# A change to a kernel

A Trainium2 kernel in raw Bass for eight cores. Each change is traced through the code before it is run; then its result is given, and at the end why.

## The inputs

From the reference program:

~~~python
kernel_name = 'mk_seq_postln_d2_jaxref_r8_5086c0'
~~~

The reference program's inputs, by name, type and shape, before any split over the cores:

~~~text
L0_attn_x: float32 [16, 256, 128]
L0_attn_log_A: float32 [128, 32]
L0_attn_B_w: float32 [32, 128]
L0_attn_B_b: float32 [32]
L0_attn_C_w: float32 [32, 128]
L0_attn_C_b: float32 [32]
L0_attn_D_skip: float32 [128]
L0_attn_dt_w: float32 [128, 128]
L0_attn_dt_b: float32 [128]
L0_ffn_w_freq_real: float32 [128, 128]
L0_ffn_w_freq_imag: float32 [128, 128]
L0_ffn_bias: float32 [128]
L1_attn_xk: float32 [4, 128, 128]
L1_attn_xv: float32 [4, 128, 128]
L1_attn_time_decay: float32 [128, 1]
L1_attn_time_first: float32 [128, 1]
L1_attn_time_mix_k: float32 [1, 1, 128]
L1_attn_time_mix_v: float32 [1, 1, 128]
L1_attn_time_mix_r: float32 [1, 1, 128]
L1_attn_Wk: float32 [128, 128]
L1_attn_Wv: float32 [128, 128]
L1_attn_Wr: float32 [128, 128]
L1_attn_Wo: float32 [128, 128]
L1_ffn_w_gate: float32 [352, 128]
L1_ffn_w_up: float32 [352, 128]
L1_ffn_w_down: float32 [128, 352]
~~~

## The kernel

This version passes the check below. Parts that the changes do not touch are left out, as marked.

~~~python
from contextlib import ExitStack
import numpy as np
import concourse.bass as bass
# ... lines 4 to 10 stand in the diff
CORES = 8
P = 128
BATCH, SEQ = 16, 256
NSEQ = BATCH // CORES
T = NSEQ * SEQ
NT = T // P
TPS = SEQ // P
NST = 32
DL = P // NST
NG = P // DL
QD = P // 32
FF = 352
FCH = [(0, 128), (128, 128), (256, 96)]
NFT = len(FCH)
QB = 16
WGU = 2 * NFT * P
# ... lines 27 to 40 stand in the diff
F_ID4 = F_DT + P
F_S0 = F_ID4 + 32
F_BC = F_S0 + QD * DL
F_X = F_BC + 2 * NST
F_RED = F_X + T
F_ID = F_RED + 60
F_END = F_ID + P
F_SECOND = F_X + SEQ
(W_FR, W_FI, W_COS, W_SIN, W_NSIN, W_K, W_V, W_R, W_O, W_CEN, W_G) = range(11)
NW = W_CEN + 1
# ... lines 51 to 55 left out
NI = len(ITEMS)
N0 = NI // NSEQ
BATCHES = [[i, i + 1] for i in range(0, NI, 2)]
BATCH_OF = [b for b, items in enumerate(BATCHES) for _ in items]
B0 = BATCH_OF[N0 - 1] + 1
# ... lines 61 to 68 left out
PREP_BANK = 7
UNITS = [(0, 0, TPS)] + [(1, t, 1) for t in range(TPS)]
NU = len(UNITS)
TILES_TO = [s * TPS + t0 + n for s, t0, n in UNITS]
UNIT_OF = [u for u, (_, _, n) in enumerate(UNITS) for _ in range(n)]
A_BANK, B_BANK = (7, 0, 2), (4, 1, 3)
V_BANK, V_COL = (Y_BANK[0], A_BANK[1], A_BANK[2]), (0, SEQ, SEQ)
G_BANK, UP_BANK = (7, 4, 0, 2), (5, 6, 1, 3)
def build(nc, first_in, mats, wq_in, out):
    with ExitStack() as ctx:
        def sb(name, shape, dt=F32):
            return ctx.enter_context(nc.sbuf_tensor(name, shape, dt))
        def sem(name):
            return ctx.enter_context(nc.semaphore(name))
        def sems(name, n=NU):
            return [sem(f"{name}{i}") for i in range(n)]
# ... lines 85 to 89 left out
        mat = sb("mat", [P, NW + 1, P])
        wq = sb("wq", [P, WQN])
# ... lines 92 to 96 left out
        nhalf = sb("nhalf", [P, TPS])
# ... lines 98 to 102 left out
        pq = sb("pq", [P, 2, P])
        mfftT = sb("mfftT", [P, P])
        mfftC = sb("mfftC", [P, P])
        cb_rep = sb("cb_rep", [P, P])
        woc = sb("woc", [P, P])
        wmix = sb("wmix", [P, 6, P])
        wgT = sb("wgT", [P, FF])
# ... lines 110 to 116 stand in the diff
        neg = sb("neg", [P, T])
        pos = sb("pos", [P, T])
        dtt = sb("dtt", [P, T])
        uu = sb("uu", [P, T])
        rest = sb("rest", [P, 2, T])
        part = sb("part", [P, 2, 3, T], BF16)
        du3 = sb("du3", [P, 2, QD, T], BF16)
# ... lines 124 to 131 left out
        squared = sb("squared", [P, 4, NSEQ, TPS, P])
        ss = both("ss", [P, 3, TPS])
        ve = both("ve", [P, 3, TPS])
        rstd = both("rstd", [P, 3, TPS])
        zc = both("zc", [P, TPS, P])
        x2 = both("x2", [P, TPS, P])
# ... lines 138 to 154 left out
        xam = both("xam", [P, SEQ // QB])
        xsc = both("xsc", [P, SEQ // QB])
        xri = both("xri", [P, SEQ // QB])
# ... lines 158 to 160 left out
        hg = tiles("hg", [P, FF])
        hv = tiles("hv", [P, FF])
        hn = tiles("hn", [P, FF])
        hgrid = tiles("hgrid", [P, FF], BF16)
        ham = tiles("ham", [P, FF // QB])
        hsc = tiles("hsc", [P, FF // QB])
        hri = tiles("hri", [P, FF // QB])
        hqT = tiles("hqT", [P, len(FCH) * P])
        ss4 = tiles("ss4", [P, 1])
        ve4 = tiles("ve4", [P, 1])
        rs4 = tiles("rs4", [P, 1])
        yo = tiles("yo", [P, P])
        bank = [ctx.enter_context(nc.psum_tensor(f"bank{i}", [P, T], F32)) for i in range(8)]
        s_first = sem("x0_vecs_dt_bc_loaded"); s_second = sem("x1_reduction_identity_loaded"); s_wq = sem("ffn_weights_loaded"); s_late = sem("late_mats_loaded")
        s_out = sem("out_stored")
# ... lines 176 to 181 stand in the diff
        hi_dt = sem("dt_parts_scalar"); hi_u = sem("u_parts_scalar")
        lo_dt = sem("dt_remainders"); lo_u = sem("u_remainders")
        moved = sem("parts_moved")
        dt_sp = sem("dt_spread"); u_sp = sem("u_spread"); decay_ok = sem("decay"); drive_ok = sem("drive")
        state_ok = sem("state"); read_g = sem("read_gpsimd"); read_v = sem("read_vector")
        red_ok = sem("batch_reduced")
        y_sb = sem("y_out"); l1_mm = sem("centred_product")
        sq1 = sem("norm1_squares"); rs1 = sem("norm1_rstd"); zc_ok = sem("fourier_rows")
        sq2 = sem("norm2_squares"); rs2 = sem("norm2_rstd"); x2_ok = sem("x2_rows")
        x2_tr = sem("x2_transposed"); x2T_ok = sem("x2_transposed_out")
        k_mm = sem("key_product"); v_mm = sem("value_product"); r_mm = sem("gate_product")
        k_min = sem("key_clamped"); kc_ok = sem("key_exp"); kce_ok = sem("key_first")
        kv_ok = sem("key_value"); kve_ok = sem("key_value_first"); sk_ok = sem("key_scan")
        skv_ok = sem("key_value_scan"); wk_ok = sem("denominator"); wkv_ok = sem("numerator")
        rec_ok = sem("denominator_inverse"); th_ok = sem("gate_tanh"); o1_ok = sem("gated_numerator")
        oT_ok = sem("time_mix"); z3_mm = sem("time_mix_rows")
        sq3 = sem("norm3_squares"); rs3 = sem("norm3_rstd"); x3_ok = sem("x3_rows")
        xq_v = sems("x_quant_vector"); xg_ok = sems("x_grid"); hgrid_ok = sems("h_grid", NT); xq_tr = sem("x_quant_transposed"); xqT_ok = sem("x_quant_out")
# ... lines 200 to 203 left out
        def blocks(a):
            return a.rearrange("p (b e) -> p b e", e=QB)
        def spread(s):
            return s.unsqueeze(2).to_broadcast([P, s.shape[1], QB])
# ... lines 208 to 211 left out
        def cols(u):
            _, t0, n = UNITS[u]
            return slice(t0 * P, (t0 + n) * P)
        def tiles_of(u):
            _, t0, n = UNITS[u]
            return range(t0, t0 + n)
        def seq_cols(s):
            return slice(s * SEQ, (s + 1) * SEQ)
# ... lines 220 to 224 left out
        def h_on_grid(t):
            return bank[UP_BANK[t]][:, 0:FF]
# ... lines 227 to 229 left out
        prepared = {}
        @block.sync
        def _(sp):
            sp.dma_start(first[:, 0:F_SECOND], first_in[:, 0:F_SECOND]).then_inc(s_first, 16)
            sp.dma_start(first[:, F_SECOND:], first_in[:, F_SECOND:]).then_inc(s_second, 16)
            sp.dma_start(wq[:, :], wq_in).then_inc(s_wq, 16)
            sp.dma_start(mat[:, W_FR:NW, :], mats[:, W_FR:NW, :]).then_inc(s_late, 16)
            for s in range(NSEQ):
                for j, (dt_done, u_done, n) in enumerate(((hi_dt, hi_u, 1), (hi_dt, hi_u, 2), (lo_dt, lo_u, 2))):
# ... lines 239 to 241 left out
                        sp.dma_start(du3[32 * j:32 * j + 32, :, q, seq_cols(s)],
                                     part[32 * q:32 * q + 32, :, j, seq_cols(s)]).then_inc(moved, 16)
            for t in range(NT):
                sp.wait_ge(yo_ok[t], 1)
                sp.dma_start(out[t * P:(t + 1) * P, :], yo[t][:, :]).then_inc(s_out, 16)
            sp.wait_ge(s_out, 16 * NT)
# ... lines 248 to 253 stand in the diff
                nc.gpsimd.memset(sk[s][:, 0:1], 0.0).then_inc(g_prep, 1)
                nc.gpsimd.memset(skv[s][:, 0:1], 0.0).then_inc(g_prep, 1)
            for a in av:
                nc.gpsimd.memset(seqs(a[:, :])[:, :, 0:1], 0.0).then_inc(g_prep, 1)
            pool.wait_ge(s_first, 16)
            nc.gpsimd.tensor_copy(bc_rep[:, :, :, :], w_bc.rearrange("p (a n) -> p a n", a=2).unsqueeze(2)
# ... lines 260 to 262 left out
            def lowest(s):
                c = seq_cols(s)
                for k, (hi, lo) in enumerate(((hi_dt, lo_dt), (hi_u, lo_u))):
                    pool.wait_ge(hi, 2 * s + 2)
                    pool.wait_ge(lo, 2 * s + 1)
                    nc.gpsimd.tensor_tensor(part[:, k, 2, c], rest[:, k, c], part[:, k, 1, c], ALU.subtract).then_inc(lo, 1)
            lowest(0)
            pool.wait_ge(c_ok, 1)
            def second_rest():
                c = seq_cols(1)
                for k, (whole, hi, lo) in enumerate(((dtt, hi_dt, lo_dt), (uu, hi_u, lo_u))):
                    pool.wait_ge(hi, 3)
                    nc.gpsimd.tensor_tensor(rest[:, k, c], whole[:, c], part[:, k, 0, c], ALU.subtract).then_inc(lo, 1)
            def second_dt_u():
# ... lines 277 to 279 left out
                nc.gpsimd.tensor_tensor(dtt[:, c], pos[:, c], neg[:, c], ALU.add).then_inc(dt_ok, 1)
                pool.wait_ge(dt_ok, 2)
                pool.wait_ge(s_second, 16)
                nc.gpsimd.tensor_tensor(uu[:, c], dtt[:, c], xt[:, c], ALU.mult).then_inc(u_ok, 1)
            def read(i):
                if i == N0:
# ... lines 286 to 289 left out
                nc.gpsimd.tensor_tensor(seqs(pp[i % NH][:, :]), seqs(hh[i % NH][:, :]), slots(crep, i),
                                        ALU.mult).then_inc(read_g, 1)
            def rsqrt(i, u, squares, done):
                s, t0, n = UNITS[u]
                w = slice(t0, t0 + n)
                pool.wait_ge(squares, TILES_TO[u])
                nc.gpsimd.tensor_scalar(ve[s][:, i, w], ss[s][:, i, w], 1.0 / P, LN_EPS, ALU.mult, ALU.add).then_inc(done, 1)
                pool.wait_ge(done, 2 * u + 1)
                nc.gpsimd.tensor_tensor(rstd[s][:, i, w], ve[s][:, i, w], nhalf[:, w], ALU.pow).then_inc(done, 1)
            def numerator(u):
# ... lines 300 to 302 left out
                nc.gpsimd.tensor_tensor(wkv[s][:, c], kve[s][:, c], skv[s][:, c], ALU.add).then_inc(wkv_ok, 1)
            def gated(u):
# ... lines 305 to 307 left out
                nc.gpsimd.tensor_tensor(o1[s][:, c], th[s][:, c], wkv[s][:, c], ALU.mult).then_inc(o1_ok, 1)
            def normalise_h(t):
                pool.wait_ge(h_v[t], 4)
                nc.gpsimd.tensor_tensor(blocks(hn[t][:, :]), blocks(hv[t][:, :]), spread(hri[t][:, :]),
                                        ALU.mult).then_inc(h_q[t], 1)
            def requantise_h(t):
# ... lines 314 to 324 stand in the diff
                nc.gpsimd.tensor_scalar(ve4[t][:, :], ss4[t][:, :], 1.0 / P, LN_EPS, ALU.mult, ALU.add).then_inc(rs4_ok[t], 1)
                pool.wait_ge(rs4_ok[t], 1)
                nc.gpsimd.tensor_tensor(rs4[t][:, :], ve4[t][:, :], nhalf[:, 0:1], ALU.pow).then_inc(rs4_ok[t], 1)
            for i in range(NI):
                if i not in VEC_READS:
                    read(i)
                if i == 3:
                    second_dt_u()
                if i == 5:
# ... lines 334 to 342 stand in the diff
                    rsqrt(1, 0, sq2, rs2)
            numerator(0)
            gated(0)
            rsqrt(0, 1, sq1, rs1)
            rsqrt(0, 2, sq1, rs1)
# ... lines 348 to 361 stand in the diff
            normalise_h(2)
            requantise_h(1)
            requantise_h(2)
            for t in range(NT):
                rsqrt4(t)
        @block.scalar
        def _(act):
            def step(ins, name):
                prepared[name] = len(prepared) + 1
                ins.then_inc(a_prep, 1)
# ... lines 372 to 374 left out
            def softplus(s):
                c = seq_cols(s)
                z = bank[PREP_BANK if s else Z_BANK][:, 0:SEQ]
                act.wait_ge(z_mm, s + 1)
                nc.scalar.activation(neg[:, c], z, ACT.Abs, bias=vec[:, V_DTB:V_DTB + 1]).then_inc(sp_abs, 1)
                act.wait_ge(sp_abs, 3 * s + 1)
                nc.scalar.activation(neg[:, c], neg[:, c], ACT.Exp, scale=-1.0).then_inc(sp_abs, 1)
                act.wait_ge(sp_abs, 3 * s + 2)
                nc.scalar.activation(neg[:, c], neg[:, c], ACT.Ln, bias=1.0).then_inc(sp_abs, 1)
            softplus(0)
            act.wait_ge(a_prep, prepared['minus A'])
            step(nc.scalar.activation(asc[:, :], asc[:, :], ACT.Copy, scale=-1.0), 'A')
            def decay(i):
# ... lines 388 to 391 left out
                for k, g in enumerate(ITEMS[i][0]):
                    ins = nc.scalar.activation(a[:, k, 1:SEQ], dt[:, k, 1:SEQ], ACT.Exp, scale=asc[:, g:g + 1])
                ins.then_inc(decay_ok, 1)
            def split_high(s):
                c = seq_cols(s)
                act.wait_ge(dt_ok, s + 1)
                nc.scalar.activation(part[:, 0, 0, c], dtt[:, c], ACT.Copy).then_inc(hi_dt, 1)
                act.wait_ge(u_ok, s + 1)
                nc.scalar.activation(part[:, 1, 0, c], uu[:, c], ACT.Copy).then_inc(hi_u, 1)
            def split_middle(s):
                c = seq_cols(s)
                act.wait_ge(lo_dt, 2 * s + 1)
                nc.scalar.activation(part[:, 0, 1, c], rest[:, 0, c], ACT.Copy).then_inc(hi_dt, 1)
                act.wait_ge(lo_u, 2 * s + 1)
                nc.scalar.activation(part[:, 1, 1, c], rest[:, 1, c], ACT.Copy).then_inc(hi_u, 1)
            def first_c():
                act.wait_ge(c_mm, 1)
                nc.scalar.activation(crep[:, seq_cols(0)], bank[C_BC][:, 0:SEQ], ACT.Identity,
                                     bias=vec[:, V_CB:V_CB + 1]).then_inc(c_ok, 1)
            def second_b_c():
                c = seq_cols(1)
                act.wait_ge(c_mm, 2)
                nc.scalar.activation(brep[:, c], bank[PREP_BANK][:, 0:SEQ], ACT.Identity,
                                     bias=vec[:, V_BB:V_BB + 1]).then_inc(b_ok, 1)
                nc.scalar.activation(crep[:, c], bank[PREP_BANK][:, SEQ:T], ACT.Identity,
                                     bias=vec[:, V_CB:V_CB + 1]).then_inc(c_ok, 1)
            def prep(g):
                if g == 1:
                    step(nc.scalar.activation(cst[:, C_D1:C_D1 + 1], vec[:, V_D:V_D + 1], ACT.Identity, bias=1.0), 'd plus 1')
                    act.wait_ge(s_second, 16)
                    act.wait_ge(a_prep, prepared['d plus 1'])
                    step(nc.scalar.activation(diag[:, :], ident, ACT.Copy, scale=cst[:, C_D1:C_D1 + 1]), 'diag')
                if g == 2:
                    step(nc.scalar.activation(cst[:, C_LAM0:C_LAM0 + 1], vec[:, V_DECAY:V_DECAY + 1], ACT.Exp), 'decay')
                    step(nc.scalar.activation(cst[:, C_FIRST:C_FIRST + 1], vec[:, V_FIRST:V_FIRST + 1], ACT.Exp), 'first')
                    step(nc.scalar.activation(cst[:, C_1MK:C_1MR + 1], vec[:, V_MK:V_MR + 1], ACT.Identity, scale=-1.0, bias=1.0), '1 - mix')
# ... lines 428 to 431 left out
                if g == 8:
                    act.wait_ge(a_prep, prepared['decay'])
                    step(nc.scalar.activation(cst[:, C_LAM:C_LAM + 1], cst[:, C_LAM0:C_LAM0 + 1], ACT.Exp, scale=-1.0), 'lam')
                    act.wait_ge(a_prep, prepared['lam'])
                    step(nc.scalar.activation(lam_row[:, :], zeros[:, :], ACT.Identity, bias=cst[:, C_LAM:C_LAM + 1]), 'lam row')
                    step(nc.scalar.activation(cst[:, C_EPS:C_EPS + 1], zeros[:, 0:1], ACT.Copy, bias=K_EPS), 'eps')
                    step(nc.scalar.activation(biasb[:, :], zeros[:, 0:P], ACT.Identity, bias=vec[:, V_BIAS:V_BIAS + 1]), 'bias')
                if g == 11:
                    act.wait_ge(p_prep, 1)
                    step(nc.scalar.activation(pq[:, :, :], bank[PREP_BANK][:, 0:2 * P].rearrange("p (a b) -> p a b", b=P),
                                              ACT.Copy, scale=1.0 / P), 'pq')
                if g == 13:
                    act.wait_ge(p_prep, 2)
                    step(nc.scalar.activation(mfftT[:, :], bank[PREP_BANK][:, 0:P], ACT.Copy), 'mfftT')
                if g == 15:
                    act.wait_ge(p_prep, 3)
                    step(nc.scalar.activation(mfftC[:, :], bank[PREP_BANK][:, 0:P], ACT.Copy), 'mfftC')
                if g == 17:
                    act.wait_ge(p_prep, 4)
                    step(nc.scalar.activation(mat[:, W_G, :], bank[PREP_BANK][:, 0:P], ACT.Copy), 'G')
                    step(nc.scalar.activation(cb_rep[:, :], bank[PREP_BANK][:, P:2 * P], ACT.Copy), 'cb')
                    step(nc.scalar.activation(woc[:, :], bank[PREP_BANK][:, 2 * P:3 * P], ACT.Copy, scale=0.5), 'woc')
                if 9 <= g < 12:
                    i = g - 9
                    if i == 0:
                        act.wait_ge(s_late, 16)
                    step(nc.scalar.activation(wmix[:, 2 * i, :], mat[:, W_K + i, :], ACT.Copy,
# ... lines 459 to 473 stand in the diff
                nc.scalar.activation(yT[s][:, c], bank[Y_BANK[s]][:, c], ACT.Copy).then_inc(y_sb, 1)
            def squares(i, u, src, done):
                s = UNITS[u][0]
                for k, t in enumerate(tiles_of(u)):
                    nc.scalar.activation(squared[:, i, s, t, :], src(k, t), ACT.Square,
                                         accum_out=ss[s][:, i, t:t + 1]).then_inc(done, 1)
            def squares1(u):
                act.wait_ge(l1_mm, u + 1)
                squares(0, u, lambda k, t: bank[A_BANK[u]][:, 2 * k * P:(2 * k + 1) * P], sq1)
            def squares2(u):
                act.wait_ge(zc_ok, TILES_TO[u])
                squares(1, u, lambda k, t: zc[UNITS[u][0]][:, t, :], sq2)
            def x2_rows(u):
                s = UNITS[u][0]
                act.wait_ge(rs2, 2 * u + 2)
                for t in tiles_of(u):
                    nc.scalar.activation(x2[s][:, t, :], zc[s][:, t, :], ACT.Copy, scale=rstd[s][:, 1, t:t + 1]).then_inc(x2_ok, 1)
            def x2_out(u):
                s, c = UNITS[u][0], cols(u)
                act.wait_ge(x2_tr, u + 1)
                nc.scalar.activation(x2T[s][:, c.start + 1:c.stop + 1], bank[A_BANK[u]][:, 0:c.stop - c.start],
                                     ACT.Copy).then_inc(x2T_ok, 1)
            def key(u):
# ... lines 497 to 500 left out
                nc.scalar.activation(kce[s][:, c], kc[s][:, c], ACT.Identity, bias=cst[:, C_EPS:C_EPS + 1],
                                     scale=cst[:, C_FIRST:C_FIRST + 1]).then_inc(kce_ok, 1)
            def gate(u):
                s, c = UNITS[u][0], cols(u)
                act.wait_ge(r_mm, u + 1)
                nc.scalar.activation(th[s][:, c], bank[B_BANK[u]][:, 0:c.stop - c.start], ACT.Tanh, scale=0.5).then_inc(th_ok, 1)
                act.wait_ge(th_ok, 2 * u + 1)
                nc.scalar.activation(th[s][:, c], th[s][:, c], ACT.Identity, bias=1.0).then_inc(th_ok, 1)
            def key_value_first(u):
                s, c = UNITS[u][0], cols(u)
                act.wait_ge(kv_ok, u + 1)
                nc.scalar.activation(kve[s][:, c], kv[s][:, c], ACT.Copy, scale=cst[:, C_FIRST:C_FIRST + 1]).then_inc(kve_ok, 1)
            def squares3(u):
                act.wait_ge(z3_mm, u + 1)
                squares(2, u, lambda k, t: tile(bank[A_BANK[u]][:, :], k), sq3)
            def x3_rows(u):
                s = UNITS[u][0]
                act.wait_ge(rs3, 2 * u + 2)
                for k, t in enumerate(tiles_of(u)):
                    nc.scalar.activation(tile(x3[s][:, :], t), tile(bank[A_BANK[u]][:, :], k), ACT.Copy,
                                         scale=rstd[s][:, 2, t:t + 1]).then_inc(x3_ok, 1)
            def x_grid(u):
                s, c = UNITS[u][0], cols(u)
                act.wait_ge(xq_v[u], 4)
                nc.scalar.activation(xg[s][:, c], x_quotient(u), ACT.Square, scale=SQ_SCALE).then_inc(xg_ok[u], 1)
            def h_grid(t):
                act.wait_ge(h_q[t], 1)
                nc.scalar.activation(hgrid[t][:, :], h_quotient(t), ACT.Square, scale=SQ_SCALE).then_inc(hgrid_ok[t], 1)
            def xq_out(u):
                s, c = UNITS[u][0], cols(u)
                act.wait_ge(xq_tr, u + 1)
                nc.scalar.activation(xqT[s][:, c], bank[B_BANK[u]][:, SEQ:SEQ + c.stop - c.start], ACT.Copy).then_inc(xqT_ok, 1)
            def silu(t):
                act.wait_ge(gu_mm[t], 1)
                nc.scalar.activation(hg[t][:, :], bank[G_BANK[t]][:, 0:FF], ACT.Silu).then_inc(hg_ok[t], 1)
            def h_out(t):
                act.wait_ge(h_tr[t], 1)
                nc.scalar.activation(hqT[t][:, 0:2 * P], bank[UP_BANK[t]][:, 0:2 * P], ACT.Copy).then_inc(hqT_ok[t], 1)
                nc.scalar.activation(hqT[t][0:96, 2 * P:3 * P], bank[UP_BANK[t]][0:96, 2 * P:3 * P], ACT.Copy).then_inc(hqT_ok[t], 1)
            def squares4(t):
                s, i = divmod(t, TPS)
                act.wait_ge(z4_mm[t], 1)
                nc.scalar.activation(squared[:, 3, s, i, :], bank[G_BANK[t]][:, 0:P], ACT.Square,
                                     accum_out=ss4[t][:, :]).then_inc(sq4[t], 1)
            def out_rows(t):
                act.wait_ge(rs4_ok[t], 2)
                nc.scalar.activation(yo[t][:, :], bank[G_BANK[t]][:, 0:P], ACT.Copy, scale=rs4[t][:, :]).then_inc(yo_ok[t], 1)
            split_high(0)
            act.wait_ge(a_prep, prepared['A'])
            for i in range(NI):
                decay(i)
                if i == 0:
                    split_middle(0)
                    first_c()
                if i == 7:
                    split_high(1)
                if i == 9:
                    split_middle(1)
# ... lines 559 to 564 stand in the diff
                    squares1(0)
                if i == N0 + 9:
                    squares2(0)
                if i == N0 + 10:
                    x2_rows(0)
            x2_out(0)
            key(0)
# ... lines 572 to 583 left out
            x2_rows(2)
            x2_out(2)
            key(1)
            key_value_first(1)
            gate(1)
            key(2)
            key_value_first(2)
# ... lines 591 to 597 stand in the diff
            x_grid(1)
            x3_rows(2)
            nc.scalar.preload_act_table_set("silu_and_others")
            x_grid(2)
# ... lines 602 to 608 stand in the diff
            silu(2)
            silu(3)
            h_out(0)
            h_grid(2)
            h_out(1)
            h_grid(3)
            squares4(0)
# ... lines 616 to 625 left out
        def _(dve):
# ... lines 627 to 631 left out
            def positive(s):
                c = seq_cols(s)
                dve.wait_ge(sp_abs, 3 * s + 1)
                nc.vector.tensor_scalar(pos[:, c], bank[PREP_BANK if s else Z_BANK][:, 0:SEQ], vec[:, V_DTB:V_DTB + 1], 0.0,
                                        ALU.add, ALU.max).then_inc(sp_pos, 1)
            def first_b():
                c = seq_cols(0)
                dve.wait_ge(b_mm, 1)
                nc.vector.tensor_scalar(brep[:, c], bank[B_BC][:, 0:SEQ], vec[:, V_BB:V_BB + 1], None,
                                        ALU.add).then_inc(b_ok, 1)
            def first_rest(k, whole, hi, lo):
                c = seq_cols(0)
                dve.wait_ge(hi, 1)
                nc.vector.tensor_tensor(rest[:, k, c], whole[:, c], part[:, k, 0, c], ALU.subtract).then_inc(lo, 1)
# ... lines 646 to 651 left out
            def first_dt_u():
                c = seq_cols(0)
                dve.wait_ge(sp_pos, 1)
                dve.wait_ge(sp_abs, 3)
                nc.vector.tensor_tensor(dtt[:, c], pos[:, c], neg[:, c], ALU.add).then_inc(dt_ok, 1)
                dve.wait_ge(dt_ok, 1)
                nc.vector.tensor_tensor(uu[:, c], dtt[:, c], xt[:, c], ALU.mult).then_inc(u_ok, 1)
            def weight_scales():
                dve.wait_ge(s_wq, 16)
# ... lines 661 to 667 stand in the diff
            first_dt_u()
            first_rest(0, dtt, hi_dt, lo_dt)
            first_b()
            first_rest(1, uu, hi_u, lo_u)
            selectors_by_part()
            def drive(i):
                if i == 0:
                    dve.wait_ge(b_ok, 1)
                if i == N0:
# ... lines 677 to 679 left out
                nc.vector.tensor_tensor(driven, driven, slots(brep, i), ALU.mult).then_inc(drive_ok, 1)
            def scan(i):
# ... lines 682 to 685 left out
                nc.vector.tensor_tensor_scan(hh[i % NH][:, :], av[i % NB][:, :], bank[U_BANK[i % NU_BANK]][:, :], 0.0,
                                             ALU.mult, ALU.add).then_inc(state_ok, 1)
            def read(i):
                dve.wait_ge(state_ok, i + 1)
                dve.wait_ge(c_ok, 1 if i < N0 else 2)
                if i >= NH:
# ... lines 692 to 709 stand in the diff
                for k, t in enumerate(tiles_of(u)):
                    nc.vector.scalar_tensor_tensor(zc[s][:, t, :], bank[A_BANK[u]][:, (2 * k + 1) * P:(2 * k + 2) * P],
                                                   rstd[s][:, 0, t:t + 1], cb_rep[:, :], ALU.mult, ALU.add).then_inc(zc_ok, 1)
            def clamp(u):
                s, c = UNITS[u][0], cols(u)
                dve.wait_ge(k_mm, u + 1)
                nc.vector.tensor_scalar(kc[s][:, c], bank[A_BANK[u]][:, 0:c.stop - c.start], K_CLAMP, None,
                                        ALU.min).then_inc(k_min, 1)
            def decayed_sum(u, total, values, done):
# ... lines 719 to 723 left out
                nc.vector.tensor_tensor_scan(total[s][:, c.start + 1:c.stop + 1], lam_row[:, c], values[s][:, c], start,
                                             ALU.mult, ALU.add).then_inc(done, 1)
# ... lines 726 to 728 left out
            def key_value(u):
# ... lines 730 to 732 left out
                nc.vector.tensor_tensor(kv[s][:, c], kc[s][:, c], bank[V_BANK[u]][:, V_COL[u]:V_COL[u] + c.stop - c.start],
                                        ALU.mult).then_inc(kv_ok, 1)
# ... lines 735 to 737 left out
            def denominator(u):
# ... lines 739 to 741 left out
                nc.vector.tensor_tensor(wk[s][:, c], kce[s][:, c], sk[s][:, c], ALU.add).then_inc(wk_ok, 1)
# ... lines 743 to 746 left out
            def time_mix(u):
# ... lines 748 to 750 left out
                nc.vector.tensor_tensor(oT[s][:, c], o1[s][:, c], rec[s][:, c], ALU.mult).then_inc(oT_ok, 1)
            def quantise_x(u, begin, end):
                s, c = UNITS[u][0], cols(u)
                b = slice(c.start // QB, c.stop // QB)
                for step in range(begin, end):
                    if step == 0:
                        dve.wait_ge(x3_ok, TILES_TO[u])
                    else:
                        dve.wait_ge(xq_v[u], step)
                    if step == 0:
                        ins = nc.vector.tensor_reduce(xam[s][:, b], blocks(x3[s][:, c]), AX.X, ALU.max,
                                                      apply_absolute_value=True)
                    if step == 1:
                        ins = nc.vector.tensor_scalar(xsc[s][:, b], xam[s][:, b], TIE_DOWN / 6.0, TIE_DOWN * 1e-12, ALU.mult, ALU.max)
                    if step == 2:
                        ins = nc.vector.reciprocal(xri[s][:, b], xsc[s][:, b])
                    if step == 3:
                        ins = nc.vector.tensor_tensor(blocks(x_quotient(u)), blocks(x3[s][:, c]), spread(xri[s][:, b]), ALU.mult)
                    if step == 4:
                        dve.wait_ge(xg_ok[u], 1)
                        ins = nc.vector.scalar_tensor_tensor(x_quotient(u), xg[s][:, c], SQ_BASE, x_quotient(u), ALU.add, ALU.add)
                    if step == 5:
                        ins = nc.vector.scalar_tensor_tensor(xn[s][:, c], xg[s][:, c], SQ_BASE, x_quotient(u), ALU.add, ALU.subtract)
                    if step == 6:
                        ins = nc.vector.tensor_tensor(blocks(xq[s][:, c]), blocks(xn[s][:, c]), spread(xsc[s][:, b]), ALU.mult)
                    ins.then_inc(xq_v[u], 1)
            def hidden(t, begin, end):
                for step in range(begin, end):
                    if step == 0:
                        dve.wait_ge(hg_ok[t], 1)
                        ins = nc.vector.tensor_tensor(hv[t][:, :], hg[t][:, :], bank[UP_BANK[t]][:, 0:FF], ALU.mult)
                    else:
                        dve.wait_ge(h_v[t], step)
                    if step == 1:
                        ins = nc.vector.tensor_reduce(ham[t][:, :], blocks(hv[t][:, :]), AX.X, ALU.max,
                                                      apply_absolute_value=True)
                    if step == 2:
                        ins = nc.vector.tensor_scalar(hsc[t][:, :], ham[t][:, :], TIE_DOWN / 6.0, TIE_DOWN * 1e-12, ALU.mult, ALU.max)
# ... lines 789 to 791 left out
            def quotient_h(t):
                dve.wait_ge(h_v[t], 4)
                nc.vector.tensor_tensor(blocks(h_quotient(t)), blocks(hv[t][:, :]), spread(hri[t][:, :]),
                                        ALU.mult).then_inc(h_q[t], 1)
            def round_h(t):
                dve.wait_ge(hgrid_ok[t], 1)
                nc.vector.scalar_tensor_tensor(h_on_grid(t), hgrid[t][:, :], SQ_BASE, h_quotient(t), ALU.add,
                                               ALU.add).then_inc(h_v[t], 1)
                dve.wait_ge(h_v[t], 5)
                nc.vector.scalar_tensor_tensor(hn[t][:, :], hgrid[t][:, :], SQ_BASE, h_on_grid(t), ALU.add,
                                               ALU.subtract).then_inc(h_v[t], 1)
            def rescale_h(t):
                dve.wait_ge(h_v[t], 6)
                nc.vector.tensor_tensor(blocks(hv[t][:, :]), blocks(hn[t][:, :]), spread(hsc[t][:, :]),
                                        ALU.mult).then_inc(h_s[t], 1)
# ... lines 807 to 810 left out
            for i in range(1, NI):
# ... lines 812 to 821 left out
                    clamp(0)
                    if i in VEC_READS:
                        read(i)
                if i == N0 + 6:
                    fourier_rows(0)
            key_scan(0)
            key_value(0)
# ... lines 829 to 840 stand in the diff
            key_value(1)
            denominator(1)
            clamp(2)
            key_value_scan(1)
            inverse(1)
            key_value(2)
# ... lines 847 to 872 left out
        def _(pe):
# ... lines 874 to 876 left out
            for _ in range(14):
# ... lines 878 to 884 left out
            for _ in range(2):
                mm(bank[Y_BANK[0]][:, :], idle[:, 0:P], idle[:, :])
            def spread_to(o, i, src, each, stacked):
                groups, s = ITEMS[i]
                c = seq_cols(s)
                for k, g in enumerate(groups):
# ... lines 891 to 900 left out
            def spread_item(i):
# ... lines 902 to 914 left out
                if i == N0:
# ... lines 916 to 926 left out
            def skip():
                pe.wait_ge(a_prep, prepared['diag'])
# ... lines 929 to 932 left out
            def reduce_batch(b):
# ... lines 934 to 939 left out
                for i in BATCHES[b]:
                    groups, s = ITEMS[i]
                    for k, g in enumerate(groups):
# ... lines 943 to 946 left out
            def second_dt():
                pe.wait_ge(s_second, 16)
                pe.wait_ge(b_ok, 1)
                mm(bank[PREP_BANK][:, 0:SEQ], w_dt, xt[:, seq_cols(1)]).then_inc(z_mm, 1)
            def second_b_c():
                pe.wait_ge(sp_abs, 4)
                pe.wait_ge(sp_pos, 2)
                mm(bank[PREP_BANK][:, 0:SEQ], w_b, xt[:, seq_cols(1)]).then_inc(b_mm, 1)
                mm(bank[PREP_BANK][:, SEQ:T], w_c, xt[:, seq_cols(1)]).then_inc(c_mm, 1)
            def weights(o, parts, by=ident):
                for at, n, src, m in parts:
                    ins = mm(o[0:n, at:at + m], src, by[0:m, 0:m])
                ins.then_inc(p_prep, 1)
            def prep(g):
                o = bank[PREP_BANK]
# ... lines 962 to 965 left out
                if g == 10:
                    pe.wait_ge(s_late, 16)
                    pe.wait_ge(c_ok, 2)
                    mm(o[:, 0:P], mat[:, W_FR, :], mat[:, W_COS, :], True, False)
                    mm(o[:, 0:P], mat[:, W_FI, :], mat[:, W_SIN, :], False, True)
                    mm(o[:, P:2 * P], mat[:, W_FI, :], mat[:, W_COS, :], True, False)
                    mm(o[:, P:2 * P], mat[:, W_FR, :], mat[:, W_NSIN, :], False, True).then_inc(p_prep, 1)
                if g == 12:
                    pe.wait_ge(a_prep, prepared['pq'])
                    mm(o[:, 0:P], mat[:, W_COS, :], pq[:, 0, :], True, False)
                    mm(o[:, 0:P], mat[:, W_NSIN, :], pq[:, 1, :], False, False)
                    mm(o[:, 0:P], ident, ident, False, True).then_inc(p_prep, 1)
                if g == 14:
                    pe.wait_ge(a_prep, prepared['mfftT'])
                    mm(o[:, 0:P], mfftT[:, :], mat[:, W_CEN, :]).then_inc(p_prep, 1)
                if g == 16:
                    pe.wait_ge(a_prep, prepared['mfftC'])
# ... lines 983 to 998 stand in the diff
                if u == 0:
                    pe.wait_ge(a_prep, prepared['woc'])
                for k, t in enumerate(tiles_of(u)):
                    ins = mm(bank[A_BANK[u]][:, 2 * k * P:(2 * k + 2) * P], tile(yT[s][:, :], t),
                             mat[:, W_CEN:W_G + 1, :].rearrange("p a d -> p (a d)"))
                ins.then_inc(l1_mm, 1)
            def x2_transpose(u):
                s = UNITS[u][0]
                pe.wait_ge(x2_ok, TILES_TO[u])
                for k, t in enumerate(tiles_of(u)):
                    ins = nc.tensor.transpose(tile(bank[A_BANK[u]][:, :], k), x2[s][:, t, :], ident)
# ... lines 1010 to 1018 left out
            def key_product(u):
                c = cols(u)
                pe.wait_ge(x2T_ok, u + 1)
                product(0, bank[A_BANK[u]][:, 0:c.stop - c.start], u, k_mm)
# ... lines 1023 to 1025 left out
            def keep_warm(n, b):
                for _ in range(n):
                    mm(bank[b][:, :], idle[:, 0:P], idle[:, :])
            def time_mix_rows(u):
                s = UNITS[u][0]
                pe.wait_ge(kv_ok, u + 1)
                for k, t in enumerate(tiles_of(u)):
                    o = tile(bank[A_BANK[u]][:, :], k)
                    mm(o, x2T[s][:, 1 + t * P:1 + (t + 1) * P], mat[:, W_CEN, :], True, False)
# ... lines 1035 to 1037 left out
                ins.then_inc(z3_mm, 1)
            def xq_transpose(u):
                s = UNITS[u][0]
                pe.wait_ge(xq_v[u], X_STEPS)
                for k, t in enumerate(tiles_of(u)):
                    ins = nc.tensor.transpose(bank[B_BANK[u]][:, SEQ + k * P:SEQ + (k + 1) * P], tile(xq[s][:, :], t), ident)
                ins.then_inc(xq_tr, 1)
# ... lines 1045 to 1051 stand in the diff
                pe.wait_ge(h_s[t], 1)
                for j, (f, n) in enumerate(FCH):
                    ins = nc.tensor.transpose(bank[UP_BANK[t]][0:n, j * P:(j + 1) * P], hv[t][:, f:f + n], ident)
                ins.then_inc(h_tr[t], 1)
            def down(t):
                s, i = divmod(t, TPS)
                o = bank[G_BANK[t]][:, 0:P]
# ... lines 1059 to 1061 left out
                for j, (f, n) in enumerate(FCH):
                    ins = mm(o, hqT[t][0:n, j * P:(j + 1) * P], wdT[0:n, j, :], False, j == len(FCH) - 1)
                ins.then_inc(z4_mm[t], 1)
            summed = 0
            for i in range(NI):
                spread_item(i)
                if i == 3:
                    skip()
                prep(i)
# ... lines 1071 to 1079 stand in the diff
            for b in range(summed, len(BATCHES)):
                reduce_batch(b)
            gate_product(0)
            centred(1)
            centred(2)
            keep_warm(4, Y_BANK[1])
            time_mix_rows(0)
            keep_warm(5, Y_BANK[1])
            x2_transpose(1)
            keep_warm(1, Y_BANK[1])
            value_product(1)
            key_product(1)
            x2_transpose(2)
            gate_product(1)
# ... lines 1094 to 1100 stand in the diff
            xq_transpose(0)
# ... lines 1102 to 1108 stand in the diff
            pe.wait_ge(h_v[0], 1)
            keep_warm(6, G_BANK[0])
            h_transpose(0)
            pe.wait_ge(h_v[1], 1)
            keep_warm(5, G_BANK[1])
            h_transpose(1)
            down(0)
            down(1)
            keep_warm(5, UP_BANK[0])
            h_transpose(2)
            keep_warm(2, UP_BANK[0])
# ... lines 1120 to 1134 left out
def layout(v):
# ... lines 1136 to 1143 left out
    slots = {W_CEN: centre,
# ... lines 1145 to 1147 left out
    wq = np.zeros((P, WQN), np.float32)
    for i, n in enumerate(("L1_ffn_w_gate", "L1_ffn_w_up")):
        for j, (f, m) in enumerate(FCH):
            wq[0:m, (i * NFT + j) * P:(i * NFT + j + 1) * P] = a(n)[f:f + m]
    wq[:, WGU:] = a("L1_ffn_w_down")
    head = np.concatenate([vecs, a("L0_attn_dt_w").T, id4,
                           ident.reshape(P, QD, P // QD)[:, :, 0:DL].reshape(P, QD * DL), a("L0_attn_B_w").T, a("L0_attn_C_w").T], axis=1)
    return {"mats": mats, "wq": wq}, head, np.concatenate([red, ident], axis=1)
# ... lines 1156 to 1168 left out
~~~

## The check

Each version is built for the chip and then run in the instruction-level simulator with its race detector on. The run must end, and the outputs must be finite and agree with the reference within bounds. A version can fail by a data race, a semaphore race, a deadlock, NaN or inf, wrong values, a read of memory that it has not written, or a refusal by the build. The simulator fills memory that was never written with NaN and refuses most reads of bytes that still belong to an earlier tile.

## Change 1, to the kernel above

~~~diff
--- before.py
+++ after.py
@@ -4,7 +4,6 @@
 from concourse import mybir
 F32 = mybir.dt.float32
 BF16 = mybir.dt.bfloat16
-I32 = mybir.dt.int32
 ALU = mybir.AluOpType
 ACT = mybir.ActivationFunctionType
 AX = mybir.AxisListType
@@ -27,14 +26,12 @@
 WQN = WGU + FF
 LN_EPS = 1e-5
 K_CLAMP, K_EPS = 60.0, 1e-8
-EXP_MASK = 0x7F800000
 X_STEPS = 7
-HALF_DOWN = 1.0 - 2.0 ** -24
-MAGIC = 1.5 * 2.0 ** 22
 SQ_SCALE = (2.0 ** 22 / 6.0) ** 0.5
 SQ_BASE = 171.0 * 2.0 ** 15
 TIE_DOWN = 1.0 + 2.0 ** -22
 VEC_QUOTIENTS = (3,)
+W_CUT = WQN // 2
 (V_DTB, V_BB, V_CB, V_D, V_DECAY, V_FIRST, V_MK, V_MV, V_MR, V_BIAS, V_LOGA) = range(11)
 NV = V_LOGA + NG
 F_DT = NV
@@ -110,7 +107,8 @@
         wuT = sb("wuT", [P, FF])
         wdT = sb("wdT", [P, len(FCH), P])
         wn = sb("wn", [P, WQN])
-        wp = sb("wp", [P, WQN])
+        wgrid = sb("wgrid", [P, WQN], BF16)
+        base = sb("base", [P, 1])
         wam = sb("wam", [P, WQN // QB])
         wsc = sb("wsc", [P, WQN // QB])
         wri = sb("wri", [P, WQN // QB])
@@ -176,6 +174,7 @@
         idle_ok = sem("idle_operand"); g_prep = sem("gpsimd_prep"); a_prep = sem("scalar_prep"); v_prep = sem("vector_prep")
         p_prep = sem("tensor_prep")
         sel_v = sem("selectors_vector"); selp_v = sem("selectors_by_part"); bc_g = sem("bc_weights_repeated"); sel_g = sem("selectors_gpsimd"); w_steps = sem("weight_quant_vector"); w_pool = sem("weight_quant_gpsimd")
+        w_grid = sem("weight_grid"); base_ok = sem("grid_base")
         z_mm = sem("dt_product"); b_mm = sem("b_product"); c_mm = sem("c_product")
         sp_abs = sem("softplus_scalar"); sp_pos = sem("softplus_positive"); dt_ok = sem("dt_ready")
         u_ok = sem("u_ready"); b_ok = sem("b_ready"); c_ok = sem("c_ready")
@@ -248,6 +247,7 @@
         @block.gpsimd
         def _(pool):
             nc.gpsimd.memset(nhalf[:, :], -0.5).then_inc(g_prep, 1)
+            nc.gpsimd.memset(base[:, :], SQ_BASE).then_inc(base_ok, 1)
             nc.gpsimd.memset(zeros[:, :], 0.0).then_inc(g_prep, 1)
             for s in range(NSEQ):
                 nc.gpsimd.memset(x2T[s][:, 0:1], 0.0).then_inc(g_prep, 1)
@@ -314,11 +314,23 @@
                 pool.wait_ge(h_v[t], 6)
                 nc.gpsimd.tensor_tensor(blocks(hv[t][:, :]), blocks(hn[t][:, :]), spread(hsc[t][:, :]),
                                         ALU.mult).then_inc(h_s[t], 1)
-            def back_on_scales(begin, end):
-                c, b = slice(begin, end), slice(begin // QB, end // QB)
-                pool.wait_ge(w_steps, 6)
-                nc.gpsimd.tensor_tensor(wn[:, c], wn[:, c], wp[:, c], ALU.subtract).then_inc(w_pool, 1)
-                pool.wait_ge(w_pool, 4 if begin else 2)
+            def half(h):
+                return slice(h * W_CUT, (h + 1) * W_CUT), slice(h * W_CUT // QB, (h + 1) * W_CUT // QB)
+            def weights_over_scale(h):
+                c, b = half(h)
+                pool.wait_ge(w_steps, 3)
+                nc.gpsimd.tensor_tensor(blocks(wn[:, c]), blocks(wq[:, c]), spread(wri[:, b]), ALU.mult).then_inc(w_pool, 1)
+            def weights_on_grid(h):
+                c, _ = half(h)
+                pool.wait_ge(w_grid, 2)
+                nc.gpsimd.tensor_tensor(wn[:, c], wn[:, c], wgrid[:, c], ALU.add).then_inc(w_pool, 1)
+            def weights_rounded(h):
+                c, _ = half(h)
+                pool.wait_ge(w_pool, 3 + h)
+                nc.gpsimd.tensor_tensor(wn[:, c], wgrid[:, c], wn[:, c], ALU.subtract).then_inc(w_pool, 1)
+            def weights_back(h):
+                c, b = half(h)
+                pool.wait_ge(w_pool, 5 + h)
                 nc.gpsimd.tensor_tensor(blocks(wq[:, c]), blocks(wn[:, c]), spread(wsc[:, b]), ALU.mult).then_inc(w_pool, 1)
             def rsqrt4(t):
                 pool.wait_ge(sq4[t], 1)
@@ -334,9 +346,15 @@
                     second_rest()
                 if i == 7:
                     lowest(1)
-                if i == 10:
-                    pool.wait_ge(w_steps, 3)
-                    nc.gpsimd.tensor_tensor(blocks(wn[:, :]), blocks(wq[:, :]), spread(wri[:, :]), ALU.mult).then_inc(w_pool, 1)
+                for h in range(2):
+                    if i == 6 + h:
+                        weights_over_scale(h)
+                    if i == 10 + 2 * h:
+                        weights_on_grid(h)
+                    if i == 14 + 2 * h:
+                        weights_rounded(h)
+                    if i == 18 + 2 * h:
+                        weights_back(h)
                 if i == N0 + 4:
                     rsqrt(0, 0, sq1, rs1)
                 if i == N0 + 6:
@@ -348,14 +366,12 @@
             rsqrt(1, 1, sq2, rs2)
             rsqrt(2, 0, sq3, rs3)
             rsqrt(1, 2, sq2, rs2)
-            back_on_scales(0, WGU)
             numerator(1)
             gated(1)
             numerator(2)
             gated(2)
             rsqrt(2, 1, sq3, rs3)
             rsqrt(2, 2, sq3, rs3)
-            back_on_scales(WGU, WQN)
             normalise_h(0)
             normalise_h(1)
             requantise_h(0)
@@ -459,15 +475,25 @@
                                               scale=vec[:, V_MK + i:V_MK + i + 1]), f'mix {2 * i}')
                     step(nc.scalar.activation(wmix[:, 2 * i + 1, :], mat[:, W_K + i, :], ACT.Copy,
                                               scale=cst[:, C_1MK + i:C_1MK + i + 1]), f'mix {2 * i + 1}')
-            def gate_up_weights():
-                for o, b, name, n in ((wgT, UP_BANK[0], 'wgT', 5), (wuT, G_BANK[0], 'wuT', 6)):
-                    act.wait_ge(p_prep, n)
-                    step(nc.scalar.activation(o[:, :], bank[b][:, 0:FF], ACT.Copy, scale=-1.0 / TIE_DOWN), name)
-            def down_weights():
-                act.wait_ge(p_prep, 7)
-                for j, (_, n) in enumerate(FCH):
-                    step(nc.scalar.activation(wdT[0:n, j, :], bank[A_BANK[1]][0:n, j * P:(j + 1) * P], ACT.Copy,
-                                              scale=-1.0 / TIE_DOWN), f'wdT {j}')
+            def weights_grid(step_no):
+                if step_no == 0:
+                    act.wait_ge(w_pool, 2)
+                    nc.scalar.activation(wgrid[:, :], wn[:, :], ACT.Square, scale=SQ_SCALE).then_inc(w_grid, 1)
+                if step_no == 1:
+                    act.wait_ge(w_grid, 1)
+                    act.wait_ge(base_ok, 1)
+                    nc.scalar.activation(wgrid[:, :], wgrid[:, :], ACT.Identity, bias=base[:, :]).then_inc(w_grid, 1)
+            def weights_out(n):
+                act.wait_ge(p_prep, n)
+                o = bank[PREP_BANK]
+                if n == 5:
+                    step(nc.scalar.activation(wgT[:, :], o[:, 0:FF], ACT.Copy, scale=TIE_DOWN ** -2), 'wgT')
+                if n == 6:
+                    step(nc.scalar.activation(wuT[:, :], o[:, 0:FF], ACT.Copy, scale=TIE_DOWN ** -2), 'wuT')
+                if n == 7:
+                    for j, (_, m) in enumerate(FCH):
+                        step(nc.scalar.activation(wdT[0:m, j, :], o[0:m, j * P:(j + 1) * P], ACT.Copy,
+                                                  scale=TIE_DOWN ** -2), f'wdT {j}')
             def y_out(u):
                 s, c = UNITS[u][0], cols(u)
                 act.wait_ge(red_ok, (B0, len(BATCHES))[s])
@@ -559,6 +585,12 @@
                 if i == N0 - 2:
                     nc.scalar.preload_act_table_set("exp_and_others")
                 prep(i)
+                if i == 8:
+                    weights_grid(0)
+                if i == 9:
+                    weights_grid(1)
+                if i in (N0 + 11, N0 + 13, N0 + 15):
+                    weights_out(5 + (i - N0 - 11) // 2)
                 if i == N0 + 4:
                     y_out(0)
                 if i == N0 + 5:
@@ -591,7 +623,6 @@
             gate(2)
             x_grid(0)
             squares3(1)
-            gate_up_weights()
             x3_rows(1)
             squares3(2)
             xq_out(0)
@@ -602,7 +633,6 @@
             silu(0)
             silu(1)
             xq_out(1)
-            down_weights()
             xq_out(2)
             h_grid(0)
             h_grid(1)
@@ -661,7 +691,7 @@
                 nc.vector.tensor_reduce(wam[:, :], blocks(wq[:, :]), AX.X, ALU.max,
                                         apply_absolute_value=True).then_inc(w_steps, 1)
                 dve.wait_ge(w_steps, 1)
-                nc.vector.tensor_scalar(wsc[:, :], wam[:, :], 1.0 / 6.0, 1e-12, ALU.mult, ALU.max).then_inc(w_steps, 1)
+                nc.vector.tensor_scalar(wsc[:, :], wam[:, :], TIE_DOWN / 6.0, TIE_DOWN * 1e-12, ALU.mult, ALU.max).then_inc(w_steps, 1)
                 dve.wait_ge(w_steps, 2)
                 nc.vector.reciprocal(wri[:, :], wsc[:, :]).then_inc(w_steps, 1)
             positive(0)
@@ -692,18 +722,6 @@
                     dve.wait_ge(red_ok, BATCH_OF[i - NH] + 1)
                 nc.vector.tensor_tensor(seqs(pp[i % NH][:, :]), seqs(hh[i % NH][:, :]), slots(crep, i),
                                         ALU.mult).then_inc(read_v, 1)
-            def rounded_weights(step):
-                if step == 0:
-                    dve.wait_ge(w_pool, 1)
-                    nc.vector.tensor_single_scalar(wp[:, :].bitcast(I32), wn[:, :].bitcast(I32), EXP_MASK,
-                                                   ALU.bitwise_and).then_inc(w_steps, 1)
-                if step == 1:
-                    dve.wait_ge(w_steps, 4)
-                    nc.vector.tensor_scalar(wp[:, :], wp[:, :], 1.0, MAGIC, ALU.max, ALU.mult).then_inc(w_steps, 1)
-                if step == 2:
-                    dve.wait_ge(w_steps, 5)
-                    nc.vector.scalar_tensor_tensor(wn[:, :], wn[:, :], HALF_DOWN, wp[:, :], ALU.mult,
-                                                   ALU.add).then_inc(w_steps, 1)
             def fourier_rows(u):
                 s = UNITS[u][0]
                 dve.wait_ge(rs1, 2 * u + 2)
@@ -829,12 +847,9 @@
             denominator(0)
             key_value_scan(0)
             inverse(0)
-            rounded_weights(0)
             time_mix(0)
             fourier_rows(1)
-            rounded_weights(1)
             fourier_rows(2)
-            rounded_weights(2)
             quantise_x(0, 0, 4)
             clamp(1)
             key_scan(1)
@@ -983,16 +998,17 @@
                     mm(o[:, 0:P], mat[:, W_CEN, :], mfftC[:, :])
                     mm(o[:, P:2 * P], biasb[:, :], mat[:, W_CEN, :])
                     mm(o[:, 2 * P:3 * P], mat[:, W_O, :], mat[:, W_CEN, :]).then_inc(p_prep, 1)
-            def gate_up_transposes():
-                pe.wait_ge(w_pool, 3)
-                pe.wait_ge(x3_ok, TILES_TO[0])
-                weights(bank[UP_BANK[0]], [(f, P, wq[0:n, j * P:(j + 1) * P], n) for j, (f, n) in enumerate(FCH)])
-                weights(bank[G_BANK[0]], [(f, P, wq[0:n, (NFT + j) * P:(NFT + j + 1) * P], n) for j, (f, n) in enumerate(FCH)])
-            def down_transposes():
-                pe.wait_ge(w_pool, 5)
-                pe.wait_ge(x3_ok, TILES_TO[1])
-                weights(bank[A_BANK[1]], [(j * P, n, wq[:, WGU + f:WGU + f + n], P) for j, (f, n) in enumerate(FCH)],
-                        mat[:, W_CEN, :])
+            def weight_transposes(n):
+                o = bank[PREP_BANK]
+                pe.wait_ge(w_pool, 8)
+                pe.wait_ge(zc_ok, TILES_TO[0])
+                if n > 5:
+                    pe.wait_ge(a_prep, prepared['wgT' if n == 6 else 'wuT'])
+                if n < 7:
+                    at = (n - 5) * NFT
+                    weights(o, [(f, P, wq[0:m, (at + j) * P:(at + j + 1) * P], m) for j, (f, m) in enumerate(FCH)])
+                else:
+                    weights(o, [(j * P, m, wq[:, WGU + f:WGU + f + m], P) for j, (f, m) in enumerate(FCH)], mat[:, W_CEN, :])
             def centred(u):
                 s = UNITS[u][0]
                 pe.wait_ge(y_sb, u + 1)
@@ -1045,7 +1061,6 @@
             def gate_up(t):
                 s, i = divmod(t, TPS)
                 pe.wait_ge(xqT_ok, UNIT_OF[t] + 1)
-                pe.wait_ge(a_prep, prepared['wuT'] if t < TPS else len(prepared))
                 mm(bank[G_BANK[t]][:, 0:FF], tile(xqT[s][:, :], i), wgT[:, :])
                 mm(bank[UP_BANK[t]][:, 0:FF], tile(xqT[s][:, :], i), wuT[:, :]).then_inc(gu_mm[t], 1)
             def h_transpose(t):
@@ -1071,9 +1086,12 @@
                 while summed < len(BATCHES) and BATCHES[summed][-1] + RED_LAG <= i:
                     reduce_batch(summed)
                     summed += 1
+                if i in (N0 + 10, N0 + 12, N0 + 14):
+                    weight_transposes(5 + (i - N0 - 10) // 2)
                 if i == N0 + 5:
                     pe.wait_ge(a_prep, prepared['woc'])
                     centred(0)
+            pe.wait_ge(a_prep, len(prepared))
             x2_transpose(0)
             key_product(0)
             value_product(0)
@@ -1094,7 +1112,6 @@
             value_product(2)
             key_product(2)
             gate_product(2)
-            gate_up_transposes()
             keep_warm(3, Y_BANK[1])
             time_mix_rows(1)
             time_mix_rows(2)
@@ -1102,7 +1119,6 @@
             gate_up(0)
             gate_up(1)
             xq_transpose(1)
-            down_transposes()
             gate_up(2)
             xq_transpose(2)
             gate_up(3)
~~~

### Trace

1. Hunks in order.
   - Imports and constants: `I32`, `EXP_MASK`, `HALF_DOWN` and `MAGIC` go; `W_CUT = WQN // 2` comes.
   - SBUF: `wp` [P, 1120] fp32 goes; `wgrid` [P, 1120] BF16 and `base` [P, 1] come.
   - Semaphores `w_grid` and `base_ok` are added.
   - Pool prologue: a memset of `base`.
   - Pool functions: `back_on_scales` is replaced by four half-width weight steps, all counting `w_pool`.
   - Pool loop: the halves are placed at i = 6, 7, 10, 12, 14, 16, 18, 20. Both `back_on_scales` calls in the tail go.
   - ACT functions: `weights_grid` (counts `w_grid`) and `weights_out` (reads PREP_BANK 7, counts `a_prep`) replace the gate/up and down copies.
   - ACT loop: grid steps at i = 8 and 9, copies at N0+11, N0+13, N0+15. The tail calls go.
   - DVE: `wsc` takes TIE_DOWN; `rounded_weights` and its three calls go.
   - PE: `weight_transposes` into bank 7 at N0+10, N0+12, N0+14. The `gate_up` wait goes, and a wait on all of `a_prep` precedes `x2_transpose(0)`.

2. Sizes. FF = 352 and WGU = 2·3·128 = 768, so WQN = 1120 and W_CUT = 560. 560/16 = 35, so `half(1)` covers columns 560:1120 and blocks 35:70, which fit `wri` and `wsc` of 70 columns. SBUF shrinks: 4480 B per partition leave with `wp`, and 2240 + 4 B arrive. This closes.

3. Arithmetic. Is a BF16 `wgrid` able to hold the base sum? SQ_BASE = 171·2^15 needs 8 significant bits, so `base` is exact. The quotient reaches about 6, its scaled square about 6·2^22, and the sum runs from 1.336·2^22 to 7.34·2^22. BF16 rounding there leaves multiples of 2^15 or coarser, whole numbers of every rounding step 0.5, 1 and 2. The step changes near |q| = 2 and |q| = 4. Around 2 any change between 1.75 and 2.25 gives the same rounded value, and around 4 between 3.5 and 4.5, so the second rounding does no harm. `wgrid - wn` gives −q, hence the positive output scale; `TIE_DOWN ** -2` removes the weight factor and the activation factor. The values hold.

4. The base operand. `base` is written by a memset that increments `base_ok`, and ACT executes `act.wait_ge(base_ok, 1)` before `bias=base[:, :]`. Covered. In-place Identity over `wgrid` has `act.wait_ge(w_grid, 1)` in front, so the Square has landed.

5. Counts of `w_pool`. In Pool order the increments are: scale half 0 → 1, scale half 1 → 2, grid 0 → 3, grid 1 → 4, rounded 0 → 5, rounded 1 → 6, back 0 → 7, back 1 → 8. The waits `3 + h`, `5 + h`, ACT's 2 and PE's 8 name the correct producers. The counts agree; whether each wait can be reached depends on what stands in front of it on each queue.

6. Queue order on Pool around i = 7. The loop body reads, in order: `if i == 7:` with `lowest(1)`, then `for h in range(2):` with `if i == 6 + h: weights_over_scale(h)`. At i = 6 half 0 gives `w_pool` = 1, once `pool.wait_ge(w_steps, 3)` is met. At i = 7, `lowest(1)` precedes `weights_over_scale(1)`. Its first wait is `pool.wait_ge(hi, 2 * s + 2)` with hi = `hi_dt` and s = 1, that is `hi_dt >= 4`. A wait blocks the Pool sequencer, so nothing behind it issues.

7. Who brings `hi_dt` to 4? All printed increments are on ACT: `split_high(0)` before the loop → 1, `split_middle(0)` at i = 0 → 2, `split_high(1)` at `if i == 7:` → 3, `split_middle(1)` at `if i == 9:` → 4. The wait for 3 in `second_rest` and the wait for 2 in the first `lowest` fit this numbering. The fourth increment therefore comes only when ACT reaches i = 9.

8. What does ACT meet before i = 9? The change adds `if i == 8: weights_grid(0)`, which begins `act.wait_ge(w_pool, 2)`. The only increments of `w_pool` are Pool's, and the second is `weights_over_scale(1)` at Pool i = 7, behind `lowest(1)`.
   - ACT at i = 8 holds for `w_pool >= 2` while the value is 1.
   - Pool at i = 7 holds in `lowest(1)` for `hi_dt >= 4` while the value is 3.
   - `split_middle(1)` is behind ACT's wait; `weights_over_scale(1)` is behind Pool's wait.
   
   Could another increment break the circle? PE only waits on `w_pool`, and the old DVE consumer is removed. Could i = 8 come after the i = 9 split? It is the same ascending loop, so no. The old code had no such circle: its first `w_pool` increment stood at Pool i = 10, and ACT never waited on `w_pool`. The cycle has no schedule that avoids it.

9. The call of `weight_scales` on DVE is in lines left out, so whether Pool's i = 6 wait for `w_steps >= 3` is met early cannot be read. Whether it is met or not, the circle of step 8 remains: if Pool holds at i = 6, `w_pool` stays at 0 and ACT still waits for 2.

10. Bank 7 afterwards. `A_BANK[0]` is also 7: `centred(0)` fills it and `fourier_rows(0)` reads it last, ending in `zc_ok`. `pe.wait_ge(zc_ok, TILES_TO[0])` with value 2 guards the first weight transpose, and the ACT squares of that bank precede `zc_ok` through `sq1` and `rs1`. The three fills are separated by the waits on `wgT` and `wuT`, and `pe.wait_ge(a_prep, len(prepared))` guards `x2_transpose(0)` against the `wdT` copies. The matmuls have disjoint columns and nothing there accumulates across fills, so the whole-bank clearing of written bits that the Trainium skill's PSUM page describes is harmless.

11. The removed waits. `gate_up` loses its wait on `wuT` and on the full `prepared`, but the same PE queue has already passed `len(prepared)` before `x2_transpose(0)`. UP_BANK[0], G_BANK[0] and A_BANK[1] are no longer used for weights, so the removed `x3_ok` guards have no access left to protect. This closes.

12. Weighing. Values, bank reuse and counts hold, with no earlier race found. The Trainium skill's hang page names an unsatisfiable set of semaphore waits as a usual kernel-level cause, and step 8 is one: ACT at i = 8 needs Pool's second scale half, and Pool at i = 7 needs ACT's i = 9 split. Every schedule reaches it or stalls before it. The forecast is a hang, well before any output is stored.

Verdict before the run: it deadlocks (chance of passing: 3 in 100).

### Result

The version deadlocked.

~~~text
DeadlockException: Deadlock detected!
simulate(): machine quiescent with 41 timeline(s) still parked — deadlock:
  core 0 I-1211: parked on SemWait { wait: SyncWait { sync_type: semaphore, id: 134, ant_name: Some("decay"), wait_mode: sem_ge_imm, wait_value: Some(10), wait_reg: None }, receive_overhead_ns: 29 }
  core 0 I-155: parked on SemWait { wait: SyncWait { sync_type: semaphore, id: 127, ant_name: Some("dt_parts_scalar"), wait_mode: sem_ge_imm, wait_value: Some(4), wait_reg: None }, receive_overhead_ns: 8 }
  core 0 I-409: parked on SemWait { wait: SyncWait { sync_type: semaphore, id: 115, ant_name: Some("weight_quant_gpsimd"), wait_mode: sem_ge_imm, wait_value: Some(2), wait_reg: None }, receive_overhead_ns: 8 }
~~~

## Trying a fix

Step 8 found it: `dt_parts_scalar` 4 is Pool's wait in `lowest(1)`, and `weight_quant_gpsimd` 2 is ACT's in `weights_grid(0)`. `decay` 10 needs ACT's i = 9. The repair moves `weights_grid(0)` behind `split_middle(1)`, ahead of `weights_grid(1)`, leaving Pool's order alone.

~~~diff
--- before.py
+++ after.py
@@ -586,5 +586,5 @@
                     nc.scalar.preload_act_table_set("exp_and_others")
                 prep(i)
-                if i == 8:
+                if i == 9:
                     weights_grid(0)
                 if i == 9:
~~~

At i = 9 ACT first runs `split_middle(1)`, whose remainders Pool has already supplied, so Pool leaves `lowest(1)` and raises `w_pool` to 2. Pool's wait for `w_grid` 2 at i = 10 then needs only ACT's i = 9. No count or allocation changes. The remaining risk is a hidden fault in the later bank 7 fills or the rounding, neither of which the stalled run reached; the order read there looks sound. Chance of passing: 87 in 100.

The patched version passed the check.

The patch cures the fault: the same check passed, though the patched version was not run on a chip. Pool's placements stay; ACT's Square loses its place ahead of `decay(9)`. Putting both halves at Pool i = 6, before `lowest(1)`, may be another mend. It was not run, and it rests on DVE's left-out call of `weight_scales` not needing ACT past i = 8. The try's "At i = 9 ACT first runs `split_middle(1)`" leaves out `decay(9)`, which stands before it, and the remainders need not be there already: `split_middle(1)` waits for them, and Pool makes them at i = 5. "`dt_parts_scalar` 4 is Pool's wait" goes too far: the message names no queue, and sync's left-out lines likely wait for that count too.

## Why change 1 failed

The rule comes from the code: a queue stops at an unmet wait, so a wait placed in one unrolled loop must not need an increment that another queue makes only after something further down the first loop. The earlier kernel was free of this circle because no printed ACT line waited on `w_pool`.

A chip would hang too: the Trainium skill's hang page lists unsatisfiable semaphore waits as a usual cause (not run).

The trace in hindsight. The forecast of a hang was right, and steps 6 to 8 decided it.

Step 11 is false: "`UP_BANK[0]`, `G_BANK[0]` and `A_BANK[1]` are no longer used for weights". `G_BANK[0]` is 7, and 7 is `PREP_BANK`, which now takes all three weight fills. What guards its later users is `pe.wait_ge(a_prep, len(prepared))` before `x2_transpose(0)`, as step 10 says.

Step 9 left open whether `w_steps >= 3` is met early. The patched version's pass answers it only as far as ACT's i = 9: ACT there waits, behind `decay(9)` and `split_middle(1)`, for `w_pool` 2, and Pool gives that only after `w_steps` has reached 3. Step 10's claim that nothing accumulates across fills rests on a matmul helper in left-out lines; the pass agrees with it.

To carry over. When work is inserted into two queues' unrolled loops, list for each new wait what stands before its increment on the producing queue, and check that none of it waits, directly or through another queue, for something behind the new wait.
